# A change to a kernel

A Trainium2 kernel in raw Bass for eight cores. Each change is traced through the code before it is run; then its result is given, and at the end why.

## The reference

~~~python
import numpy as np
import jax
import jax.numpy as jnp
def _softmax(x, axis=-1):
    return jax.nn.softmax(x, axis=axis)
def _gelu(x):
    return jax.nn.gelu(x, approximate=True)
def _silu(x):
    return jax.nn.silu(x)
def _sigmoid(x):
    return jax.nn.sigmoid(x)
def _layernorm(x, axis=-1, eps=1e-5):
    m = jnp.mean(x, axis=axis, keepdims=True)
    v = jnp.var(x, axis=axis, keepdims=True)
    return (x - m) / jnp.sqrt(v + eps)
def _scatter_add(tgt, idx, src, axis=0):
    return tgt.at[idx].add(src)
def _segment_sum(src, seg, n):
    return jax.ops.segment_sum(src, seg, n)
kernel_name = 'mk_prb_d1_jaxref_1024_9348d3'
def setup_inputs(seed: int = 0):
    np.random.seed(seed)
    _w = jnp.asarray
    def _L0_attn_setup():
        import jax, jax.numpy as jnp
        import numpy as np
        import math
        D_MODEL, N_HEADS, D_K, D_C, D_HR = (1024, 8, 128, 32, 32)
        B, S = (4, 2048)
        key = jax.random.key(seed)
        ks = jax.random.split(key, 17)
        def lin(k, fan_in, fan_out):
            lim = 1.0 / math.sqrt(fan_in)
            kw, kb = jax.random.split(k)
            W = jax.random.uniform(kw, (fan_in, fan_out), jnp.float32, -lim, lim)
            b = jax.random.uniform(kb, (fan_out,), jnp.float32, -lim, lim)
            return (W, b)
        W_DQ, b_DQ = lin(ks[0], D_MODEL, D_C)
        W_UQ, b_UQ = lin(ks[1], D_C, N_HEADS * D_K)
        W_DKV, b_DKV = lin(ks[2], D_MODEL, D_C)
        W_UK, b_UK = lin(ks[3], D_C, N_HEADS * D_K)
        W_UV, b_UV = lin(ks[4], D_C, N_HEADS * D_K)
        W_QR, b_QR = lin(ks[5], D_C, N_HEADS * D_HR)
        W_KR, b_KR = lin(ks[6], D_MODEL, D_HR)
        W_O, b_O = lin(ks[7], N_HEADS * D_K, D_MODEL)
        h_t = jax.random.normal(ks[8], (B, S, D_MODEL), jnp.float32)
        return {'h_t': h_t, 'W_DQ': W_DQ, 'b_DQ': b_DQ, 'W_UQ': W_UQ, 'b_UQ': b_UQ, 'W_DKV': W_DKV, 'b_DKV': b_DKV, 'W_UK': W_UK, 'b_UK': b_UK, 'W_UV': W_UV, 'b_UV': b_UV, 'W_QR': W_QR, 'b_QR': b_QR, 'W_KR': W_KR, 'b_KR': b_KR, 'W_O': W_O, 'b_O': b_O}
    _L0_attn_in = _L0_attn_setup()
    def _L0_ffn_setup():
        import jax, jax.numpy as jnp
        import numpy as np
        B, T, D, E, FF, K = (4, 1024, 1024, 8, 2048, 2)
        SINKHORN_ITERS = 3
        def _sinkhorn(log_alpha, iters=SINKHORN_ITERS):
            for _ in range(iters):
                log_alpha = log_alpha - jax.nn.logsumexp(log_alpha, axis=-1, keepdims=True)
                log_alpha = log_alpha - jax.nn.logsumexp(log_alpha, axis=-2, keepdims=True)
            gates = jnp.exp(log_alpha)
            return gates / (jnp.sum(gates, axis=-1, keepdims=True) + 1e-08)
        key = jax.random.key(seed)
        ks = jax.random.split(key, 7)
        scale = 0.02
        return {'x': jax.random.normal(ks[0], (B, T, D), dtype=jnp.float32), 'router_w': jax.random.normal(ks[1], (E, D), dtype=jnp.float32) * scale, 'router_b': jnp.zeros((E,), dtype=jnp.float32), 'temperature': jnp.ones((1,), dtype=jnp.float32) * 0.5, 'wg': jax.random.normal(ks[2], (E, D, FF), dtype=jnp.float32) * scale, 'wp': jax.random.normal(ks[3], (E, D, FF), dtype=jnp.float32) * scale, 'wo': jax.random.normal(ks[4], (E, FF, D), dtype=jnp.float32) * scale}
    _L0_ffn_in = _L0_ffn_setup()
    _d = {
        "L0_attn_h_t": _L0_attn_in["h_t"],
        "L0_attn_W_DQ": _L0_attn_in["W_DQ"],
        "L0_attn_b_DQ": _L0_attn_in["b_DQ"],
        "L0_attn_W_UQ": _L0_attn_in["W_UQ"],
        "L0_attn_b_UQ": _L0_attn_in["b_UQ"],
        "L0_attn_W_DKV": _L0_attn_in["W_DKV"],
        "L0_attn_b_DKV": _L0_attn_in["b_DKV"],
        "L0_attn_W_UK": _L0_attn_in["W_UK"],
        "L0_attn_b_UK": _L0_attn_in["b_UK"],
        "L0_attn_W_UV": _L0_attn_in["W_UV"],
        "L0_attn_b_UV": _L0_attn_in["b_UV"],
        "L0_attn_W_QR": _L0_attn_in["W_QR"],
        "L0_attn_b_QR": _L0_attn_in["b_QR"],
        "L0_attn_W_KR": _L0_attn_in["W_KR"],
        "L0_attn_b_KR": _L0_attn_in["b_KR"],
        "L0_attn_W_O": _L0_attn_in["W_O"],
        "L0_attn_b_O": _L0_attn_in["b_O"],
        "L0_ffn_router_w": _L0_ffn_in["router_w"],
        "L0_ffn_router_b": _L0_ffn_in["router_b"],
        "L0_ffn_temperature": _L0_ffn_in["temperature"],
        "L0_ffn_wg": _L0_ffn_in["wg"],
        "L0_ffn_wp": _L0_ffn_in["wp"],
        "L0_ffn_wo": _L0_ffn_in["wo"],
    }
    _x0 = _d["L0_attn_h_t"]
    _d["L0_attn_h_t"] = jax.random.normal(jax.random.fold_in(jax.random.key(seed), 1), (8, 2048, 1024), dtype=_x0.dtype)
    del _x0
    return _d
def reference(L0_attn_h_t, L0_attn_W_DQ, L0_attn_b_DQ, L0_attn_W_UQ, L0_attn_b_UQ, L0_attn_W_DKV, L0_attn_b_DKV, L0_attn_W_UK, L0_attn_b_UK, L0_attn_W_UV, L0_attn_b_UV, L0_attn_W_QR, L0_attn_b_QR, L0_attn_W_KR, L0_attn_b_KR, L0_attn_W_O, L0_attn_b_O, L0_ffn_router_w, L0_ffn_router_b, L0_ffn_temperature, L0_ffn_wg, L0_ffn_wp, L0_ffn_wo):
    def _L0_attn_ref(h_t, W_DQ, b_DQ, W_UQ, b_UQ, W_DKV, b_DKV, W_UK, b_UK, W_UV, b_UV, W_QR, b_QR, W_KR, b_KR, W_O, b_O):
        import jax, jax.numpy as jnp
        import numpy as np
        import math
        D_MODEL, N_HEADS, D_K, D_C, D_HR = (1024, 8, 128, 32, 32)
        B, S = (4, 2048)
        b, s, _ = h_t.shape
        c_q = h_t @ W_DQ + b_DQ
        c_kv = h_t @ W_DKV + b_DKV
        q_c = (c_q @ W_UQ + b_UQ).reshape(b, s, N_HEADS, D_K).transpose(0, 2, 1, 3)
        k_c = (c_kv @ W_UK + b_UK).reshape(b, s, N_HEADS, D_K).transpose(0, 2, 1, 3)
        v_c = (c_kv @ W_UV + b_UV).reshape(b, s, N_HEADS, D_K).transpose(0, 2, 1, 3)
        q_r = (c_q @ W_QR + b_QR).reshape(b, s, N_HEADS, D_HR).transpose(0, 2, 1, 3)
        k_r = (h_t @ W_KR + b_KR)[:, None, :, :]
        k_r = jnp.broadcast_to(k_r, (b, N_HEADS, s, D_HR))
        q = jnp.concatenate([q_c, q_r], axis=-1)
        k = jnp.concatenate([k_c, k_r], axis=-1)
        scale = 1.0 / math.sqrt(D_K + D_HR)
        scores = jnp.einsum('bhsd,bhtd->bhst', q, k) * scale
        attn = jax.nn.softmax(scores, axis=-1)
        o = jnp.einsum('bhst,bhtd->bhsd', attn, v_c)
        o = o.transpose(0, 2, 1, 3).reshape(b, s, N_HEADS * D_K)
        return o @ W_O + b_O
    def _L0_ffn_ref(x, router_w, router_b, temperature, wg, wp, wo):
        import jax, jax.numpy as jnp
        import numpy as np
        B, T, D, E, FF, K = (4, 1024, 1024, 8, 2048, 2)
        SINKHORN_ITERS = 3
        def _sinkhorn(log_alpha, iters=SINKHORN_ITERS):
            for _ in range(iters):
                log_alpha = log_alpha - jax.nn.logsumexp(log_alpha, axis=-1, keepdims=True)
                log_alpha = log_alpha - jax.nn.logsumexp(log_alpha, axis=-2, keepdims=True)
            gates = jnp.exp(log_alpha)
            return gates / (jnp.sum(gates, axis=-1, keepdims=True) + 1e-08)
        temp = jnp.maximum(temperature, 0.1)
        scores = (jnp.einsum('btd,ed->bte', x, router_w) + router_b) / temp
        gates = _sinkhorn(scores)
        topk_vals, topk_idx = jax.lax.top_k(gates, K)
        topk_gates = topk_vals / (jnp.sum(topk_vals, axis=-1, keepdims=True) + 1e-08)
        g = jax.nn.relu(jnp.einsum('btd,edf->btef', x, wg))
        p = jnp.einsum('btd,edf->btef', x, wp)
        all_out = jnp.einsum('btef,efd->bted', g * p, wo)
        gathered = jnp.take_along_axis(all_out, topk_idx[..., None], axis=2)
        expert_out = jnp.sum(gathered * topk_gates[..., None], axis=2)
        return x + expert_out
    x = L0_attn_h_t
    xn = _layernorm(x, axis=-1)
    x = x + _L0_attn_ref(xn, L0_attn_W_DQ, L0_attn_b_DQ, L0_attn_W_UQ, L0_attn_b_UQ, L0_attn_W_DKV, L0_attn_b_DKV, L0_attn_W_UK, L0_attn_b_UK, L0_attn_W_UV, L0_attn_b_UV, L0_attn_W_QR, L0_attn_b_QR, L0_attn_W_KR, L0_attn_b_KR, L0_attn_W_O, L0_attn_b_O) + _L0_ffn_ref(xn, L0_ffn_router_w, L0_ffn_router_b, L0_ffn_temperature, L0_ffn_wg, L0_ffn_wp, L0_ffn_wo)
    return x
~~~

## The kernel

This version passes the check below. Parts that the changes do not touch are left out, as marked.

~~~python
import math
import contextlib
import numpy as np
import ml_dtypes
import concourse.bass as bass
import concourse.mybir as mybir
F32 = mybir.dt.float32
BF16 = mybir.dt.bfloat16
F16 = mybir.dt.float16
I32 = mybir.dt.int32
AF = mybir.ActivationFunctionType
ALU = mybir.AluOpType
AX = mybir.AxisListType
D = 1024
# ... lines 15 to 18 left out
E = 8
FF = 2048
EPS = 1e-5
SC = 1.0 / math.sqrt(DK + DHR)
CAP = 544
# ... lines 24 to 36 stand in the diff
             + ["t_pre", "t_tr", "t_pj", "t_tm", "t_q", "t_s", "t_pv", "t_uz", "t_gt", "t_wp",
# ... lines 38 to 44 stand in the diff
GPOS = {"A1": 0, "A2": 1, "P1": 2, "P2": 3, "A3": 4, "P3": 5, "A4": 6}
GLEN = 7
A5POS = 3 * GLEN
RKPOS = A5POS + 10
LSPOS = RKPOS + 6
def gate_steps(n):
    out = []
    if n < 3 * GLEN:
        for nm, o in GPOS.items():
            if n % GLEN == o:
                out.append((nm, n // GLEN))
    if n == A5POS:
        out.append(("A5", 0))
    if n == RKPOS:
        out.append(("RK", 0))
    if n == LSPOS:
        out.append(("LS", 0))
# ... lines 62 to 64 left out
    nv = len([x for x in V_TILES if x <= i])
    return nv, i + 1 - nv
UNIT_OF = {_e: _e + 1 for _e in range(7)}
# ... lines 68 to 73 stand in the diff
    if e not in UNIT_OF:
        return []
    return list(range(K1 if e == 0 else 0, 16))
def next_unit(e):
    return UNIT_OF.get(e + 1)
def projected(e, ft):
    if e % 2 == 0 or ft not in YFT:
        return []
    i = 4 * (e // 2) + 2 * YFT.index(ft)
    return [i, i + 1]
def plan():
    where, before, last, order = {}, {}, {}, [0, 1, 2, 3]
    def use(u, allowed):
        k = [x for x in order if x in allowed][0]
        order.remove(k)
        order.append(k)
# ... lines 90 to 108 left out
        for ft in range(16):
# ... lines 110 to 127 left out
def freed(use):
# ... lines 129 to 151 left out
    if k == "G":
        return "s_relu", 16 * i + use[2] + 1
    if k == "P":
        return "v_h", 16 * i + use[2] + 1
    if JORD[use[2]] == 4:
        return "v_er", 2 * i + 1
    return "v_ea", 5 * i + use[2] + 1
def build_nc(T):
    NT = T // 128
    NB = T // 512
    WHERE, BEFORE = plan()
    nc = bass.Bass("TRN2", target_bir_lowering=False)
    dx = nc.dram_tensor("x", [T, D], F32, kind="ExternalInput").ap()
    dy = nc.dram_tensor("y", [T, D], F32, kind="ExternalOutput").ap()
    dw = {}
    for nm, shp in [("wo_attn", [H * DK, D]), ("wg", [E, D, FF]), ("wp", [E, D, FF]), ("wexp", [E, FF, D]),
# ... lines 168 to 177 stand in the diff
        for nm, shp, dt in [
            ("cb", [128, 512], BF16), ("cf", [128, KW], F32), ("tok", [128, NT, 1], F32), ("io", [128, 5], F16), ("rb16", [128, 2 * NT], F16),
            ("wcat", [128, 8, 104], BF16),
            ("rbB", [128, 8], F32), ("tmpB", [128, 4], F32), ("epsc", [128, 1], F32),
            ("P96", [128, T], BF16), ("kk2", [128, T], BF16), ("ckt", [128, NT, 32], BF16),
            ("Gt", [128, 8, 64], BF16), ("gcst", [128, 8], BF16), ("wpr", [128, 2, D], BF16), ("c0", [1, D], BF16),
            ("qt", [128, 2, 2, 512], BF16), ("Eb", [128, 4, 1024], BF16),
            ("ucp", [128, 512], F32), ("zcp", [128, 512], F32), ("rz", [128, 512], F32),
# ... lines 186 to 193 stand in the diff
            ("rl", [128, 2, CAP], BF16),
        ]:
            S[nm] = en(nc.sbuf_tensor("s_" + nm, shp, dt)).ap()
        pb = en(nc.psum_tensor("psum8", [128, 4096], F32)).ap()
        pbf = pb.bitcast(BF16)
        m = {s: en(nc.semaphore("sem_" + s)) for s in SEM_NAMES}
# ... lines 200 to 202 left out
        for q, nm in enumerate(("eyeb", "onesb", "ltri")):
# ... lines 204 to 206 left out
        S["ec"] = S["cf"][:, KE:KE + 24].rearrange("p (k e) -> p k e", k=3)
        S["bcat"] = S["cf"][0:96, KB:KB + 1]
# ... lines 209 to 217 stand in the diff
        xbk = [S["xT"][:, :, 0:512], S["Eb"].rearrange("p a b -> p (a b)")[:, 0:4096].rearrange(
            "p (c t) -> p c t", c=8)]
        pre = S["yg"].rearrange("p a b -> p (a b)").bitcast(BF16)
# ... lines 221 to 224 left out
        lav = S["la"].rearrange("p (i e) -> p i e", e=8)
        gexv = S["gex"].rearrange("p (i e) -> p i e", e=8)
# ... lines 227 to 230 left out
        oh1 = S["oh"][:, 0, :].rearrange("p (i e) -> p i e", e=8)
        oh2 = S["oh"][:, 1, :].rearrange("p (i e) -> p i e", e=8)
        obh = S["yg"].rearrange("p a b -> p (a b)").bitcast(F16)[:, 0:4096].rearrange("p (b j) -> p b j", j=32)
# ... lines 234 to 238 left out
        gk = S["gk"].rearrange("p (i e) -> p i e", e=8)
# ... lines 240 to 258 left out
        def _(q):
# ... lines 260 to 263 left out
            q.dma_start(out=S["cb"], in_=dw["pb"]).then_inc(m["qc"], 16)
            q.dma_start(out=S["cf"], in_=dw["pk"][:, 0:KW]).then_inc(m["qc2"], 16)
            q.dma_start(out=wst, in_=dw["pk"][:, KW:KF].rearrange("p (k w) -> p k w", k=3)).then_inc(m["qc2"], 16)
            for i in range(2, XSLOTS):
                load_x(i)
# ... lines 269 to 280 stand in the diff
                    i = 4 * b + k
                    q.dma_start(out=yg[k], in_=dy[i * 128:(i + 1) * 128, :]).then_inc(m["al%d" % k], 16)
                for k in range(4):
                    i = 4 * b + k
                    q.wait_ge(m["v_y"], i + 1)
                    q.dma_start(out=dy[i * 128:(i + 1) * 128, :], in_=yg[k]).then_inc(m["as"], 16)
            q.wait_ge(m["yi"], 16 * NT)
            q.wait_ge(m["as"], 16 * NT)
            q.wait_ge(m["sc"], 80 * E)
            q.wait_ge(m["v_fl"], 1)
            bad = q.value_load(S["fl"][0:1, 1:2])
            with q.If(bad > 0):
                q.wait_ge(m["r_sl"], 8)
                q.dma_start(out=dxs2.rearrange("(j p) d -> p j d", p=128),
                            in_=rzr.unsqueeze(1).broadcast_to([128, E * REG // 128, D])).then_inc(m["r_z"], 16)
# ... lines 296 to 300 left out
                for b in range(E * 4):
# ... lines 302 to 305 left out
                    for j in range(4):
                        n = 4 * b + j
                        q.wait_ge(m["r_so"], n + 1)
                        q.dma_start(out=dor2[n * 128:(n + 1) * 128, :], in_=S["yg"][:, 0, :]).then_inc(m["r_st"], 16)
                for i in range(NT):
# ... lines 311 to 314 left out
                    q.dma_start(out=dy[i * 128:(i + 1) * 128, :], in_=rgx[:, 0, :]).then_inc(m["r_y"], 16)
                q.wait_ge(m["r_y"], 16 * NT)
        @block.gpsimd
        def _(g):
            g.memset(warm, 0.0).then_inc(m["p_wm"], 1)
            g.dma_start(out=pre[0:33, 0:4096], in_=dw["pw"]).then_inc(m["qk"], 16)
            g.dma_start(out=S["c0"], in_=dw["bo"].rearrange("(o d) -> o d", o=1)).then_inc(m["qk"], 16)
            g.dma_start(out=S["Gt"][64:97, :, 32:64], in_=dw["pq"].rearrange("p (h c) -> p h c", h=8)).then_inc(m["qk"], 16)
            def load_w(e, i):
                w = NW * e + i
                dst = ring[:, w % NW, :]
                if i < 8:
                    hf, gp, ch = i // 4, (i % 4) // 2, i % 2
                    if e >= 1:
                        g.wait_ge(m["t_p" if gp else "t_g"], 16 * (e - 1) + 8 * hf + 8)
                    src = dw["wp" if gp else "wg"][e, :, hf * 1024:(hf + 1) * 1024]
                    g.dma_start(out=dst.rearrange("p (c f) -> p c f", c=4),
                                in_=src.rearrange("(p c) f -> p c f", c=8)[:, 4 * ch:4 * ch + 4, :]).then_inc(m["w%d" % i], 16)
                else:
                    k = i - 8
                    if e >= 1:
                        if k < 3:
                            g.wait_ge(m["t_wf"], 3 * (e - 1) + k + 1)
                        else:
                            g.wait_ge(m["t_o"], 5 * e)
# ... lines 340 to 370 stand in the diff
                        g.wait_ge(m["yg%d" % j], 16 * (e + 1))
                g.wait_ge(m["v_ea"], 5 * e + q + 1)
                j = JORD[q]
                r = 128 if j < 4 else 32
                off = bass.IndirectOffsetOnAxis(ap=S["lsts"][0:r, 5 * e + j:5 * e + j + 1], axis=0)
                g.indirect_dma_start(out=dy, out_offset=off, in_=yg[j][0:r, :], in_offset=None,
                                     bounds_check=T - 1, oob_is_err=False).then_inc(m["sc"], 16)
            for i in range(NT):
                g.wait_ge(m["s_xn"], i + 1)
                g.tensor_scalar(xin[:, i % XSLOTS, :], xin[:, i % XSLOTS, :], S["rsd"][:, i, 1:2], S["nmr"][:, i:i + 1],
                                ALU.mult, ALU.add).then_inc(m["p_r"], 1)
                if i == 0:
                    g.wait_ge(m["qc"], 16)
                    g.tensor_copy(iobj, iob.unsqueeze(2).broadcast_to([128, 128, 32])).then_inc(m["p_mv"], 1)
                if i == 12:
                    g.wait_ge(m["x3"], 32)
                    load_w(0, 0)
                    load_w(0, 1)
            g.wait_ge(m["w0"], 16)
            load_w(0, 2)
            g.wait_ge(m["w1"], 16)
            load_w(0, 3)
            g.wait_ge(m["w2"], 16)
            g.wait_ge(m["yi"], 16 * NT)
            load_w(0, 4)
            load_w(0, 5)
            g.wait_ge(m["t_pj"], NB)
            g.wait_ge(m["v_tk"], 1)
            g.wait_ge(m["v_t"], 18)
            g.tensor_tensor(oev.rearrange("p (k i) e -> p k i e", k=2),
                            S["oh"].rearrange("p k (i e) -> p k i e", e=8),
                            S["tok"].unsqueeze(1).broadcast_to([128, 2, NT, 8]), ALU.mult).then_inc(m["p_mv"], 1)
            g.wait_ge(m["p_mv"], 2)
            g.wait_ge(m["v_g"], 40)
            g.tensor_tensor(obv[:, 0:NT, :].rearrange("p j (e a) -> p j e a", a=5),
# ... lines 406 to 431 stand in the diff
                if e + 1 < E:
                    for i in range(8, NW):
                        load_w(e + 1, i)
            g.wait_ge(m["v_fl"], 1)
            bad = g.value_load(S["fl"][0:1, 1:2])
            with g.If(bad > 0):
                g.wait_ge(m["r_z"], 16)
                for i in range(NT):
                    g.wait_ge(m["r_xn"], i + 1)
                    for k in range(2):
                        g.indirect_dma_start(out=dxs2, out_offset=bass.IndirectOffsetOnAxis(ap=rsl[:, k, i:i + 1], axis=0),
                                             in_=rxn, in_offset=None).then_inc(m["r_sc"], 16)
                for b in range(E * 4):
# ... lines 445 to 458 left out
                g.wait_ge(m["r_st"], 16 * E * 16)
                for i in range(NT):
                    if i >= 1:
                        g.wait_ge(m["r_vy"], i)
                    for k in range(2):
                        g.indirect_dma_start(out=rgg[:, k, :], out_offset=None, in_=dor2,
                                             in_offset=bass.IndirectOffsetOnAxis(ap=rsl[:, k, i:i + 1], axis=0)
                                             ).then_inc(m["r_g"], 16)
                    g.wait_ge(m["r_x"], 16 * (NT + i + 1))
                    g.tensor_scalar(rgx[:, 0, :], rgx[:, 0, :], S["rsd"][:, i, 1:2], S["nmr"][:, i:i + 1],
                                    ALU.mult, ALU.add).then_inc(m["r_pr"], 1)
        @block.tensor
        def _(t):
# ... lines 472 to 474 left out
            def prep_transposes():
                t.wait_ge(m["qk"], 3 * 16)
# ... lines 477 to 685 left out
            def up(e, ft, i, nm, sem):
                k = take((nm, e, ft))
                for c in range(8):
# ... lines 689 to 691 left out
                    wt = ring[:, wi, :].rearrange("p (c f) -> p c f", c=4)
# ... lines 693 to 696 left out
            def down(e, q):
                k = take(("O", e, q))
                j = JORD[q]
                for f in range(16):
# ... lines 701 to 704 left out
                    wt = ring[:, 8 + f // 4, :].rearrange("p (f d) -> p f d", f=4)
# ... lines 706 to 712 left out
            def down_rest(e, q):
                k = take(("O", e, q))
                for f4 in range(4):
                    wt = ring[:, 8 + f4, :].rearrange("p (f d) -> p f d", f=4)
# ... lines 717 to 761 left out
            with t.If(bad > 0):
                for b in range(E * 4):
# ... lines 764 to 771 left out
                    for ft in range(16):
# ... lines 773 to 777 left out
                        for i, sem in ((0, "r_tg"), (1, "r_tp")):
                            wt = rwc[:, i, :].rearrange("p (c f) -> p c f", c=8)
# ... lines 780 to 785 left out
                    for j in range(4):
# ... lines 787 to 789 left out
                        for f in range(16):
                            wt = rwc[:, 2 + f // 4, :].rearrange("p (f d) -> p f d", f=4)
# ... lines 792 to 834 left out
        def _(v):
# ... lines 836 to 961 left out
                done(v.tensor_tensor(S["selb"].rearrange("p (i e) -> p i e", e=8), oh1, oh2, ALU.add))
# ... lines 963 to 975 left out
            def ranks_of(k):
                o = k * 1024
                v.wait_ge(m["t_gt"], 10)
                rk = pb[:, o:o + 128].rearrange("p (i e) -> p i e", e=8)
                v.tensor_tensor(gexv, oh1, rk, ALU.mult).then_inc(m["v_g"], 1)
                v.tensor_tensor(lav, oh2, rk, ALU.mult).then_inc(m["v_g"], 1)
                v.tensor_copy(S["rk"], pb[:, o:o + 128]).then_inc(m["v_t"], 1)
                v.reduce_max(gs[0:1, 0, 7:8], pb[0:1, o + 512:o + 520], axis=AX.X).then_inc(m["v_t"], 1)
                r, a = S["rab"][:, 0], S["rab"][:, 1]
                v.wait_ge(m["v_g"], 32)
                v.reduce_sum(r[:, 0, :].unsqueeze(2), gexv, axis=AX.X).then_inc(m["v_g"], 1)
                v.reduce_sum(r[:, 1, :].unsqueeze(2), lav, axis=AX.X).then_inc(m["v_g"], 1)
                v.wait_ge(m["v_t"], 27)
                v.tensor_copy(S["fl"][0:1, 0:1], gs[0:1, 0, 7:8]).then_inc(m["v_t"], 1)
                v.wait_ge(m["v_g"], 34)
                v.tensor_scalar(a, r, 128.0, None, ALU.is_ge).then_inc(m["v_g"], 1)
                for q in range(3):
                    v.wait_ge(m["v_g"], 35 + q)
                    v.scalar_tensor_tensor(a, r, 128.0 * (q + 2), a, ALU.is_ge, ALU.add).then_inc(m["v_g"], 1)
# ... lines 995 to 1004 left out
                v.tensor_tensor(obh, iobj, rb.unsqueeze(1).broadcast_to([128, 128, 2 * NT]), ALU.is_equal
                                ).then_inc(m["v_ob"], 1)
                v.wait_ge(m["v_g"], 40)
                v.tensor_tensor(obv[:, NT:2 * NT, :].rearrange("p j (e a) -> p j e a", a=5),
                                oev[:, NT:2 * NT, :].unsqueeze(3).broadcast_to([128, NT, 8, 5]),
                                oa[:, NT:2 * NT, :].unsqueeze(2).broadcast_to([128, NT, 8, 5]), ALU.mult
                                ).then_inc(m["v_ob"], 1)
            def lists_of(k):
                o = k * 1024
                v.wait_ge(m["t_gt"], 11)
                v.tensor_scalar(S["lst"], pb[:, o:o + 40], -1.0, 0.0, ALU.add, ALU.max).then_inc(m["v_ls"], 1)
            def scatter_lists(k):
                o = k * 1024
                v.tensor_scalar(S["lz"], pb[:, o:o + 40], 0.0, float(2 * T), ALU.is_equal, ALU.mult).then_inc(m["v_ls"], 1)
# ... lines 1019 to 1029 stand in the diff
            def copy_unit(u):
                v.wait_ge(m["t_pv"], 16 * (u + 1))
                v.wait_ge(m["v_un"], u)
# ... lines 1033 to 1035 left out
            def finish_unit(u):
# ... lines 1037 to 1039 left out
                else:
                    v.wait_ge(m["s_uz"], 2)
                v.reciprocal(S["rz"], S["zcp"]).then_inc(m["v_rz"], 1)
                v.wait_ge(m["v_rz"], 2 * u + 1)
                v.tensor_tensor(S["un"][:, gg, qb * 512:(qb + 1) * 512], S["ucp"], S["rz"], ALU.mult
                                ).then_inc(m["v_un"], 1)
                v.reduce_max(S["zst"][:, u:u + 1], S["zcp"], axis=AX.X)
                v.tensor_reduce(S["zst"][:, 8 + u:9 + u], S["zcp"], axis=AX.X, op=ALU.min).then_inc(m["v_rz"], 1)
            def add_expert(e, q):
# ... lines 1049 to 1061 stand in the diff
                    v.scalar_tensor_tensor(yt, rs[0:32, :], w, yt, ALU.mult, ALU.add).then_inc(m["v_er"], 1)
                    v.wait_ge(m["v_er"], 2 * e + 2)
                    v.scalar_tensor_tensor(yt, rs[32:64, :], w, yt, ALU.mult, ALU.add).then_inc(m["v_ea"], 1)
            def add_projection(i):
                v.wait_ge(m["al%d" % (i % 4)], 16 * (i // 4 + 1))
                v.wait_ge(m["t_y"], i + 1)
                v.tensor_tensor(yg[i % 4], yg[i % 4], slot(WHERE[("Y", i)]), ALU.add).then_inc(m["v_y"], 1)
            def gating(n2):
                for nm, it in gate_steps(n2):
                    if nm == "A1":
                        v.wait_ge(m["s_g"], 4 * it + 1)
                        v.reduce_sum(gs[:, :, 1:2], gexv, axis=AX.X).then_inc(m["v_g"], 1)
                    if nm == "A2":
                        v.wait_ge(m["s_g"], 4 * it + 2)
                        v.tensor_tensor(lav, lav, gs[:, :, 2:3].broadcast_to([128, NT, 8]), ALU.subtract
                                        ).then_inc(m["v_g"], 1)
                        v.wait_ge(m["v_g"], 10 * it + 4)
                        v.reduce_max(cs[:, 0, :], laT, axis=AX.X).then_inc(m["v_g"], 1)
                    if nm == "P1":
                        o = WHERE[(nm, it)] * 1024
                        v.wait_ge(m["t_gt"], 3 * it + 1)
                        v.reduce_max(gs[0:8, 0, 3:4], pb[0:8, o:o + 128], axis=AX.X).then_inc(m["v_g"], 1)
                        v.wait_ge(m["v_g"], 10 * it + 6)
                        v.tensor_scalar(cs[0:8, 1, :], S["eyef"][0:8, 0:8], gs[0:8, 0, 3:4], None, ALU.mult
                                        ).then_inc(m["v_g"], 1)
                    if nm == "P2":
                        o = WHERE[(nm, it)] * 1024
                        v.wait_ge(m["t_gt"], 3 * it + 2)
                        v.tensor_tensor(lav, lav, pb[:, o:o + 8].unsqueeze(1).broadcast_to([128, NT, 8]),
                                        ALU.subtract).then_inc(m["v_g"], 1)
                    if nm == "A3":
                        v.wait_ge(m["s_g"], 4 * it + 3)
                        v.reduce_sum(cs[:, 2, :], gexT, axis=AX.X).then_inc(m["v_g"], 1)
                    if nm == "A4":
                        v.wait_ge(m["s_g"], 4 * it + 4)
                        v.tensor_tensor(lav, lav, cs[:, 3, :].unsqueeze(1).broadcast_to([128, NT, 8]),
                                        ALU.subtract).then_inc(m["v_g"], 1)
                        if it < 2:
# ... lines 1100 to 1105 stand in the diff
                        lists_of(WHERE[(nm, it)])
            def weights(i):
                k = WHERE[("W", i)]
                v.wait_ge(m["t_wp"], i + 1)
                if i < 2:
                    v.tensor_copy(S["wpr"][:, i, :], slot(k)).then_inc(m["v_pre"], 1)
                else:
                    v.wait_ge(m["qk"], 3 * 16)
                    for dh in range(2):
                        v.tensor_tensor(S["c0"][:, dh * 512:(dh + 1) * 512], bank(2 * k + dh)[0:1, :],
                                        S["c0"][:, dh * 512:(dh + 1) * 512], ALU.add).then_inc(m["v_pre"], 1)
# ... lines 1117 to 1132 left out
            def range_sums():
                v.reduce_max(cs[:, 0, 0:1], S["zst"][:, 0:8], axis=AX.X).then_inc(m["v_zf"], 1)
                v.tensor_reduce(cs[:, 0, 1:2], S["zst"][:, 8:16], axis=AX.X, op=ALU.min).then_inc(m["v_zf"], 1)
# ... lines 1136 to 1139 left out
                v.tensor_tensor(cs[:, 0, 3:4], cs[:, 0, 0:1], cs[:, 0, 2:3], ALU.add).then_inc(m["v_zf"], 1)
            def set_flag():
                v.tensor_scalar(gs[0:1, 0, 6:7], gs[0:1, 0, 7:8], float(CAP), None, ALU.is_gt).then_inc(m["v_fl2"], 1)
                v.wait_ge(m["t_zf"], 1)
                v.wait_ge(m["v_fl2"], 2)
# ... lines 1145 to 1153 stand in the diff
                    n = 16 * e + ft
                    v.wait_ge(m["s_relu"], n + 1)
                    v.wait_ge(m["t_p"], n + 1)
                    v.tensor_tensor(hT[:, ft, :].rearrange("p (a b) -> p a b", a=2),
                                    S["rl"][:, n % 2, :].rearrange("p (a b) -> p a b", a=2),
                                    slot(k).rearrange("p (a b) -> p a b", a=2)[:, :, 0:HC], ALU.mult
                                    ).then_inc(m["v_h"], 1)
                    if e == 0 and ft in WFT:
                        weights(WFT.index(ft))
                    for i in projected(e, ft):
                        add_projection(i)
                    if e + 1 == E and ft == 10:
                        range_sums()
                for q in range(5):
                    add_expert(e, q)
                    if q == 2 and next_unit(e) is not None:
                        evac_q(next_unit(e), WHERE[("Q", next_unit(e))])
# ... lines 1171 to 1176 stand in the diff
                        copy_unit(UNIT_OF[e])
                    if q == 2 and e in UNIT_OF:
                        finish_unit(UNIT_OF[e])
            v.wait_ge(m["v_fl"], 1)
            bad = v.value_load(S["fl"][0:1, 1:2])
            with v.If(bad > 0):
                v.wait_ge(m["sc"], 80 * E)
                v.memset(rzr, 0.0).then_inc(m["r_sl"], 1)
                v.memset(rrl, 1.0).then_inc(m["r_sl"], 1)
                v.tensor_tensor(gk, S["rk"].rearrange("p (i e) -> p i e", e=8),
                                S["ec"][:, 2:3, :].broadcast_to([128, NT, 8]), ALU.add).then_inc(m["r_sl"], 1)
                v.wait_ge(m["r_sl"], 3)
                v.tensor_tensor(gexv, oh1, gk, ALU.mult).then_inc(m["r_sl"], 1)
                v.tensor_tensor(lav, oh2, gk, ALU.mult).then_inc(m["r_sl"], 1)
                v.wait_ge(m["r_sl"], 5)
                v.reduce_sum(gs[:, :, 0:1], gexv, axis=AX.X).then_inc(m["r_sl"], 1)
                v.reduce_sum(gs[:, :, 1:2], lav, axis=AX.X).then_inc(m["r_sl"], 1)
                v.wait_ge(m["r_sl"], 7)
                v.tensor_copy(rsl.rearrange("p k i -> p i k"), gs[:, :, 0:2]).then_inc(m["r_sl"], 1)
                for b in range(E * 4):
# ... lines 1197 to 1200 left out
                    for ft in range(16):
# ... lines 1202 to 1204 left out
                        v.tensor_tensor(hT[:, ft, 0:512], S["rl"][:, 0, 0:512], bank(1), ALU.mult).then_inc(m["r_vh"], 1)
                for i in range(NT):
                    for h in range(H):
# ... lines 1208 to 1212 left out
                        v.reduce_max(rst[:, 0:1], pb[:, 0:T], axis=AX.X).then_inc(m["r_vz"], 1)
                        v.wait_ge(m["r_vz"], 2 * n + 1)
                        v.tensor_scalar(rst[:, 1:2], rst[:, 0:1], -SC, None, ALU.mult).then_inc(m["r_vm"], 1)
# ... lines 1216 to 1239 left out
        def _(s):
# ... lines 1241 to 1276 left out
            def exp(n2):
# ... lines 1278 to 1280 left out
                s.activation(out=S["Eb"][:, n2 % 4, :], in_=slot(WHERE[("S", n2)]), func=AF.Exp, scale=SC
                             ).then_inc(m["s_ex"], 1)
            def gating(n2):
                for nm, it in gate_steps(n2):
                    if nm == "A1":
                        s.wait_ge(m["v_g"], 10 * it + 2)
                        s.activation(out=S["gex"], in_=S["la"], func=AF.Exp).then_inc(m["s_g"], 1)
                    if nm == "A2":
                        s.wait_ge(m["v_g"], 10 * it + 3)
                        s.activation(out=gs[:, :, 2:3].squeeze(2), in_=gs[:, :, 1:2].squeeze(2), func=AF.Ln
                                     ).then_inc(m["s_g"], 1)
                    if nm == "A3":
                        s.wait_ge(m["v_g"], 10 * it + 8)
                        s.activation(out=S["gex"], in_=S["la"], func=AF.Exp).then_inc(m["s_g"], 1)
                    if nm == "A4":
                        o = WHERE[("P3", it)] * 1024
                        s.wait_ge(m["t_gt"], 3 * it + 3)
                        s.activation(out=cs[:, 3, :], in_=pb[:, o:o + 8], func=AF.Ln).then_inc(m["s_g"], 1)
                    if nm == "A5":
                        s.wait_ge(m["v_g"], 30)
                        s.activation(out=S["gex"], in_=S["la"], func=AF.Exp).then_inc(m["s_g"], 1)
            for n2 in range(32 + 2 * K1):
                exp(n2)
                gating(n2)
                if n2 == 33:
                    s.wait_ge(m["t_pv"], 16)
                    s.activation(out=S["ucp"], in_=bank(6), func=AF.Copy).then_inc(m["s_uz"], 1)
                    s.activation(out=S["zcp"], in_=bank(7), func=AF.Copy).then_inc(m["s_uz"], 1)
            for e in range(E):
                u = UNIT_OF.get(e)
                kts = key_tiles(e)
                for ft in range(16):
                    k = WHERE[("G", e, ft)]
                    n = 16 * e + ft
                    s.wait_ge(m["t_g"], n + 1)
                    if n >= 2:
                        s.wait_ge(m["v_h"], n - 1)
                    s.activation(out=S["rl"][:, n % 2, :].rearrange("p (a b) -> p a b", a=2),
                                 in_=slot(k).rearrange("p (a b) -> p a b", a=2)[:, :, 0:HC], func=AF.Relu
                                 ).then_inc(m["s_relu"], 1)
                    if ft < len(kts):
                        exp(32 * u + 2 * kts[ft])
                        exp(32 * u + 2 * kts[ft] + 1)
                q = JORD.index(4)
# ... lines 1325 to 1330 stand in the diff
            with s.If(bad > 0):
                s.wait_ge(m["r_sl"], 8)
# ... lines 1333 to 1338 left out
                for b in range(E * 4):
# ... lines 1340 to 1345 left out
                    for j in range(4):
# ... lines 1347 to 1350 left out
                        s.activation(out=S["yg"][:, 0, :], in_=pb[:, 2 * 512:4 * 512], func=AF.Copy).then_inc(m["r_so"], 1)
# ... lines 1352 to 1390 left out
def kernel(**inputs):
    from concourse.bass_utils import run_bass_kernel_spmd
    x = np.asarray(inputs["L0_attn_h_t"], np.float32)
    B, T, _ = x.shape
# ... lines 1395 to 1398 left out
~~~

## The check

Each version is built for the chip and then run in the instruction-level simulator with its race detector on. The run must end, and the outputs must be finite and agree with the reference within bounds. A version can fail by a data race, a semaphore race, a deadlock, NaN or inf, wrong values, a read of memory that it has not written, or a refusal by the build. The simulator fills memory that was never written with NaN and refuses most reads of bytes that still belong to an earlier tile.

## Change 1, to the kernel above

~~~diff
--- before.py
+++ after.py
@@ -24,13 +24,13 @@
 HC = CAP // 2
 REG = 2048
 ZMAX = 1e25
-ROWS = E * CAP
+RW = D + 2 * E
 NW = 12
 KB, KR, KT, KE, KV, KP, KI, KO, KW = 0, 1, 9, 10, 34, 50, 51, 179, 307
 KF = KW + 768
 BF = ml_dtypes.bfloat16
 XSLOTS = 12
-SEM_NAMES = (["qc", "qk", "qwo", "qc2", "xw", "xs", "yi", "wt", "wl", "sc", "as"]
+SEM_NAMES = (["qc", "qk", "qwo", "qc2", "xw", "xs", "yi", "wt", "sc", "as"]
              + ["x%d" % i for i in range(XSLOTS)]
              + ["al%d" % i for i in range(4)] + ["yg%d" % i for i in range(5)]
              + ["w%d" % i for i in range(NW)]
@@ -38,7 +38,7 @@
                 "t_x", "t_g", "t_p", "t_o", "t_wf", "t_y",
                 "v_pre", "v_st", "v_nm", "v_tr", "v_tm", "v_q", "v_uz", "v_rz", "v_un", "v_g", "v_t",
                 "v_h", "v_x", "v_ea", "v_y", "v_wt",  "v_zf", "v_wc", "v_rt", "v_ob", "v_ls", "p_mv", "p_wm", "v_tk", "s_tr", "v_fl", "v_fl2", "t_zf",
-                "s_sd", "s_xn", "s_pj", "s_ex", "s_g", "s_relu", "s_uz", "v_er", "s_rs", "p_r"]
+                "s_sd", "s_xn", "s_pj", "s_ex", "s_g", "s_relu", "s_uz", "v_er", "v_wl", "s_rs", "p_r"]
              + ["r_z", "r_x", "r_xn", "r_sc", "r_sl", "r_xs", "r_w", "r_wo", "r_tx", "r_vx", "r_tg", "r_tp", "r_sr", "r_vh",
                 "r_to", "r_so", "r_st", "r_tq", "r_vq", "r_ts", "r_vm", "r_se", "r_te", "r_ve", "r_tu", "r_vz",
                 "r_vu", "r_tn", "r_vn", "r_ty", "r_g", "r_pr", "r_vc", "r_vy", "r_y"])
@@ -68,6 +68,7 @@
 K1 = 8
 JORD = (0, 4, 1, 2, 3)
 XAT = ((0, 1), (), (2, 3), (4,), ())
+GFT = ((1, 2, 3, 4, 5), (10, 11, 12, 13, 14))
 WFT = (7, 8, 9)
 YFT = (5, 6)
 def key_tiles(e):
@@ -168,10 +169,9 @@
                     ("pw", [33, 4 * D]), ("pq", [33, H * DHR]), ("bo", [D]), ("pk", [128, KF])]:
         dw[nm] = nc.dram_tensor(nm, shp, F32, kind="ExternalInput").ap()
     dw["pb"] = nc.dram_tensor("pb", [128, 512], BF16, kind="ExternalInput").ap()
-    dxn = nc.dram_tensor("xn_rows", [T, D], BF16, kind="Internal").ap()
+    dxn = nc.dram_tensor("xn_rows", [T, RW // 2], I32, kind="Internal").ap()
     dxs2 = nc.dram_tensor("xs_all", [E * REG, D], BF16, kind="Internal").ap()
     dor2 = nc.dram_tensor("out_all", [E * REG, D], F32, kind="Internal").ap()
-    dwt = nc.dram_tensor("w_rows", [T, E], F32, kind="Internal").ap()
     with contextlib.ExitStack() as stack:
         en = stack.enter_context
         S = {}
@@ -186,8 +186,8 @@
             ("un", [128, 2, T], BF16), ("zst", [128, 16], F32),
             ("bst", [128, 4, 12], F32), ("mv", [128, NT, 2], F32), ("rsd", [128, NT, 2], F32), ("nmr", [128, NT], F32),
             ("la", [128, 128], F32), ("gex", [128, 128], F32), ("gs", [128, 16, 8], F32), ("cs", [128, 4, 8], F32),
-            ("oh", [128, 2, 128], F32), ("gk", [128, 128], F32), ("selb", [128, 128], BF16), ("rk", [128, 128], F32),
-            ("lst", [128, 40], I32), ("lsts", [128, 40], I32), ("lz", [128, 40], F32), ("wl", [128, 2, 5, E], F32),
+            ("oh", [128, 2, 128], F32), ("gk", [128, 128], F32), ("wr", [128, 128], F32), ("selb", [128, 128], BF16), ("rk", [128, 128], F32),
+            ("lst", [128, 40], I32), ("lsts", [128, 40], I32), ("lz", [128, 40], F32), ("wl", [128, 2, 5], F32),
             ("rab", [128, 2, 2, NT], F32), ("w12", [128, 2, NT], F32), ("cnt", [128, 8], BF16), ("fl", [1, 4], I32),
             ("xT", [128, 8, CAP], BF16), ("yg", [128, 4, D], F32),
             ("moe", [128, 16 * D], BF16), ("ring", [128, NW, 4096], BF16),
@@ -209,9 +209,10 @@
         wst = S["un"][:, 1, :].bitcast(F32)[:, 0:768].rearrange("p (k w) -> p k w", k=3)
         xn = S["moe"].rearrange("p (i d) -> p i d", i=NT)
         hT = S["moe"][:, 0:16 * CAP].rearrange("p (f t) -> p f t", f=16)
-        xsb = S["moe"][:, 16 * CAP:16 * CAP + 5 * D].rearrange("p (j d) -> p j d", j=5)
+        xsb = S["moe"][:, 16 * CAP:16 * CAP + 5 * RW].rearrange("p (j d) -> p j d", j=5)
+        xsw = S["moe"][:, 16 * CAP:16 * CAP + 5 * RW].bitcast(F32).rearrange("p (j d) -> p j d", j=5)[:, :, D // 2:]
         yg = [S["yg"][:, j, :] for j in range(4)]
-        yg.append(S["moe"][:, 16 * CAP + 5 * D:16 * CAP + 7 * D].bitcast(F32))
+        yg.append(S["moe"][:, 16 * CAP + 5 * RW:16 * CAP + 5 * RW + 2 * D].bitcast(F32))
         rs = S["moe"][0:64, 16 * CAP:16 * CAP + 2 * D].bitcast(F32)
         WO = ring[:, 8:10, :].rearrange("p a (c d) -> p (a c) d", d=D)
         xin = ring[:, 4:10, :].rearrange("p a b -> p (a b)").bitcast(F32).rearrange("p (s d) -> p s d", s=XSLOTS)
@@ -269,12 +270,13 @@
             for i in range(NT):
                 q.wait_ge(m["p_r"], i + 1)
                 q.dma_start(out=dy[i * 128:(i + 1) * 128, :], in_=xin[:, i % XSLOTS, :]).then_inc(m["yi"], 16)
-                q.dma_start(out=dxn[i * 128:(i + 1) * 128, :], in_=xn[:, i, :]).then_inc(m["xw"], 16)
+                q.dma_start(out=dxn[i * 128:(i + 1) * 128, 0:D // 2], in_=xn[:, i, :].bitcast(I32)).then_inc(m["xw"], 16)
                 if i + XSLOTS < NT:
                     q.wait_ge(m["yi"], 16 * (i + 1))
                     load_x(i + XSLOTS)
             q.wait_ge(m["v_wt"], 3)
-            q.dma_start(out=dwt.rearrange("(i p) e -> p i e", p=128), in_=gexv).then_inc(m["wt"], 16)
+            q.dma_start(out=dxn.rearrange("(i p) w -> p i w", p=128)[:, :, D // 2:],
+                        in_=S["wr"].bitcast(I32).rearrange("p (i w) -> p i w", i=NT)).then_inc(m["wt"], 16)
             for b in range(NB):
                 q.wait_ge(m["sc"], 80 * (2 * b + 1))
                 for k in range(4):
@@ -340,31 +342,26 @@
                     src = dw["wexp"][e, k * 512:(k + 1) * 512, :]
                     g.dma_start(out=dst.rearrange("p (f d) -> p f d", f=4),
                                 in_=src.rearrange("(f p) d -> p f d", p=128)).then_inc(m["w%d" % i], 16)
-            def gather_x(e):
-                if e >= 1:
+            def gather_x(e, j):
+                if j == 0 and e >= 1:
                     g.wait_ge(m["t_x"], 5 * e)
-                if e >= 2:
+                    g.wait_ge(m["v_wl"], 2 * e)
+                if j == 0 and e >= 2:
                     g.wait_ge(m["v_ea"], 5 * (e - 2) + 2)
-                for j in range(5):
-                    r = 128 if j < 4 else 32
-                    g.indirect_dma_start(out=xsb[0:r, j, :], out_offset=None, in_=dxn,
-                                         in_offset=bass.IndirectOffsetOnAxis(ap=S["lst"][0:r, 5 * e + j:5 * e + j + 1], axis=0)
-                                         ).then_inc(m["xs"], 16)
-            def gather_y(e):
-                if e >= 1:
+                r = 128 if j < 4 else 32
+                off = bass.IndirectOffsetOnAxis(ap=S["lst"][0:r, 5 * e + j:5 * e + j + 1], axis=0)
+                g.indirect_dma_start(out=xsb[0:r, j, :].bitcast(I32), out_offset=None, in_=dxn, in_offset=off
+                                     ).then_inc(m["xs"], 16)
+            def gather_y(e, q):
+                if q == 0 and e >= 1:
                     g.wait_ge(m["sc"], 80 * e)
-                if e % 2 == 1:
+                if q == 0 and e % 2 == 1:
                     g.wait_ge(m["as"], 64 * (e // 2 + 1))
-                for j in JORD:
-                    r = 128 if j < 4 else 32
-                    off = bass.IndirectOffsetOnAxis(ap=S["lst"][0:r, 5 * e + j:5 * e + j + 1], axis=0)
-                    g.indirect_dma_start(out=S["wl"][0:r, e % 2, j, :], out_offset=None, in_=dwt, in_offset=off
-                                         ).then_inc(m["wl"], 16)
-                for j in JORD:
-                    r = 128 if j < 4 else 32
-                    off = bass.IndirectOffsetOnAxis(ap=S["lst"][0:r, 5 * e + j:5 * e + j + 1], axis=0)
-                    g.indirect_dma_start(out=yg[j][0:r, :], out_offset=None, in_=dy, in_offset=off
-                                         ).then_inc(m["yg%d" % j], 16)
+                j = JORD[q]
+                r = 128 if j < 4 else 32
+                off = bass.IndirectOffsetOnAxis(ap=S["lst"][0:r, 5 * e + j:5 * e + j + 1], axis=0)
+                g.indirect_dma_start(out=yg[j][0:r, :], out_offset=None, in_=dy, in_offset=off
+                                     ).then_inc(m["yg%d" % j], 16)
             def scatter_y(e, q):
                 if q == 0:
                     for j in range(5):
@@ -406,26 +403,34 @@
                             oev[:, 0:NT, :].unsqueeze(3).broadcast_to([128, NT, 8, 5]),
                             oa[:, 0:NT, :].unsqueeze(2).broadcast_to([128, NT, 8, 5]), ALU.mult).then_inc(m["p_mv"], 1)
             g.wait_ge(m["xw"], NT * 16)
+            g.wait_ge(m["wt"], 16)
             g.wait_ge(m["v_ls"], 1)
-            gather_x(0)
+            for j in range(5):
+                gather_x(0, j)
             g.dma_start(out=WO, in_=dw["wo_attn"].rearrange("(c p) d -> p c d", p=128)).then_inc(m["qwo"], 16)
             load_w(0, 6)
             load_w(0, 7)
             load_w(0, 10)
             load_w(0, 11)
-            g.wait_ge(m["t_wp"], 3)
-            load_w(0, 8)
-            load_w(0, 9)
-            g.wait_ge(m["wt"], 16)
-            g.wait_ge(m["v_ls"], 3)
-            gather_y(0)
             for e in range(E):
+                xft, yft = (GFT[1], GFT[0]) if e in (2, 4, 6) else GFT
+                for ft in range(16):
+                    if ft == 8 and e + 1 < E:
+                        for i in range(4):
+                            load_w(e + 1, i)
+                    if e == 0 and ft == 9:
+                        g.wait_ge(m["t_wp"], 3)
+                        load_w(0, 8)
+                        load_w(0, 9)
+                        g.wait_ge(m["v_ls"], 3)
+                    if ft in xft and e + 1 < E:
+                        g.wait_ge(m["t_g"], 16 * e + ft)
+                        gather_x(e + 1, xft.index(ft))
+                    if ft in yft:
+                        g.wait_ge(m["t_g"], 16 * e + ft)
+                        gather_y(e, yft.index(ft))
                 if e + 1 < E:
-                    gather_x(e + 1)
-                if e >= 1:
-                    gather_y(e)
-                if e + 1 < E:
-                    for i in range(8):
+                    for i in range(4, 8):
                         load_w(e + 1, i)
                 for q in range(5):
                     scatter_y(e, q)
@@ -1019,11 +1024,13 @@
                 v.wait_ge(m["v_ls"], 2)
                 v.scalar_tensor_tensor(S["lsts"], pb[:, o:o + 40], -1.0, S["lz"], ALU.add, ALU.add).then_inc(m["v_ls"], 1)
             def weight_rows():
-                for k, (oh, dst) in enumerate(((oh1, gexv), (oh2, lav))):
+                wr = S["wr"].rearrange("p (i e) -> p i e", e=8)
+                v.wait_ge(m["v_t"], 25)
+                for k, (oh, dst) in enumerate(((oh1, wr), (oh2, gk))):
                     v.tensor_tensor(dst, oh, S["w12"][:, k, :].unsqueeze(2).broadcast_to([128, NT, 8]), ALU.mult
                                     ).then_inc(m["v_wt"], 1)
                 v.wait_ge(m["v_wt"], 2)
-                v.tensor_tensor(gexv, gexv, lav, ALU.add).then_inc(m["v_wt"], 1)
+                v.tensor_tensor(wr, wr, gk, ALU.add).then_inc(m["v_wt"], 1)
             def evac_q(u, k):
                 v.wait_ge(m["t_q"], u + 1)
                 v.tensor_copy(S["qt"][:, u % 2, :, :].rearrange("p a b -> p (a b)"), slot(k)).then_inc(m["v_q"], 1)
@@ -1049,13 +1056,13 @@
                 j = JORD[q]
                 ps = slot(WHERE[("O", e, q)])
                 v.wait_ge(m["t_o"], 5 * e + q + 1)
-                v.wait_ge(m["wl"], 80 * (e + 1))
+                v.wait_ge(m["v_wl"], 2 * e + 2)
                 v.wait_ge(m["yg%d" % j], 16 * (e + 1))
                 if j < 4:
-                    v.scalar_tensor_tensor(yg[j], ps, S["wl"][:, e % 2, j, e:e + 1], yg[j], ALU.mult, ALU.add
+                    v.scalar_tensor_tensor(yg[j], ps, S["wl"][:, e % 2, j:j + 1], yg[j], ALU.mult, ALU.add
                                            ).then_inc(m["v_ea"], 1)
                 else:
-                    w, yt = S["wl"][0:32, e % 2, j, e:e + 1], yg[j][0:32, :]
+                    w, yt = S["wl"][0:32, e % 2, j:j + 1], yg[j][0:32, :]
                     v.wait_ge(m["s_rs"], e + 1)
                     v.tensor_tensor(rs, rs, ps[0:64, :], ALU.add).then_inc(m["v_er"], 1)
                     v.wait_ge(m["v_er"], 2 * e + 1)
@@ -1100,6 +1107,7 @@
                             d1(it + 1)
                     if nm == "A5":
                         top2()
+                        weight_rows()
                     if nm == "RK":
                         ranks_of(WHERE[(nm, it)])
                     if nm == "LS":
@@ -1145,9 +1153,12 @@
                 v.tensor_tensor(gs[0:1, 0, 5:6], gs[0:1, 0, 6:7], bank(6)[0:1, 0:1], ALU.add).then_inc(m["v_fl2"], 1)
                 v.wait_ge(m["v_fl2"], 3)
                 v.tensor_scalar(S["fl"][0:1, 1:2], gs[0:1, 0, 5:6], 1.0, None, ALU.min).then_inc(m["v_fl"], 1)
+            def slot_weights(e):
+                v.tensor_copy(S["wl"][:, e % 2, 0:4].unsqueeze(2), xsw[:, 0:4, e:e + 1]).then_inc(m["v_wl"], 1)
+                v.tensor_copy(S["wl"][0:32, e % 2, 4:5], xsw[0:32, 4, e:e + 1]).then_inc(m["v_wl"], 1)
             for j in range(5):
                 evac_rows(0, j)
-            weight_rows()
+            slot_weights(0)
             for e in range(E):
                 for ft in range(16):
                     k = WHERE[("P", e, ft)]
@@ -1171,6 +1182,8 @@
                     if e + 1 < E:
                         for j in XAT[q]:
                             evac_rows(e + 1, j)
+                            if j == 0:
+                                slot_weights(e + 1)
                     elif q == 0:
                         set_flag()
                     if q == 0 and e in UNIT_OF:
@@ -1325,6 +1338,7 @@
                 s.wait_ge(m["t_o"], 5 * e + q + 1)
                 if e + 1 < E:
                     s.wait_ge(m["t_x"], 5 * (e + 1) + 2)
+                    s.wait_ge(m["v_wl"], 2 * (e + 2))
                 s.activation(out=rs, in_=slot(WHERE[("O", e, q)])[64:128, :], func=AF.Copy).then_inc(m["s_rs"], 1)
             s.wait_ge(m["v_fl"], 1)
             bad = s.value_load(S["fl"][0:1, 1:2])
~~~

### Trace

1. Hunks in order.
- Constants: `ROWS` goes and `RW = D + 2 * E` = 1040 comes. Semaphore `wl` goes, `v_wl` comes, so the total is unchanged. `GFT` is added.
- DRAM: `dxn` becomes [T, 520] I32; `dwt` goes.
- SBUF: `wr` [128,128] F32 is added; `wl` shrinks to [128,2,5].
- Views: `xsb` has pitch 1040, `xsw` is its F32 tail, `yg[4]` moves.
- Sync queue: rows go to columns 0:512 of `dxn`, weights to 512:520.
- Pool: `gather_x(e, j)` and `gather_y(e, q)` are split and spread over `ft`; the `wl` gathers go; `load_w(e+1, 0..3)` is issued at `ft == 8`; a `wt` wait precedes `gather_x(0, j)`.
- Vector: `weight_rows` runs after `top2()` on `wr` and `gk`; `slot_weights` is new; `add_expert` waits `v_wl`.
- Scalar: one more wait before `rs` is written.

2. Space. Growth is 512 − 280 = 232 bytes per partition. All tensor lines are printed with the diff. The large ones are ring 98304, moe 32768, yg 16384, xT 8704, Eb 8192, un 8192; P96, kk2, wpr and qt 4096 each; rl 2176; c0, ucp, zcp and rz 2048 each: 199296. The rest: cb 1024, cf 1228, tok 64, io 10, rb16 64, wcat 1664, rbB/tmpB/epsc 52, ckt 1024, Gt 1024, gcst 16, zst 64, bst/mv/rsd/nmr 512, la/gex/gs/cs 1664, oh 1024, gk/wr/rk 1536, selb 256, lst/lsts/lz 480, wl 40, rab/w12/cnt/fl 416: 12162. The total is 211458 against about 208 KiB (the Trainium skill's SBUF page: 224 KiB less 16 KiB). Rounding the odd sizes to 32 bytes adds under 200. It fits.

3. Views in `moe`, 16384 elements wide. `hT` ends at 8704. `xsb` covers 8704 to 13904. `yg[4]` covers 13904 to 15952, below 16384. `xsw`: 5200 bf16 is 2600 F32, five rows of 520, and `[:, :, 512:]` leaves 8 weights. Every slot starts at an even bf16 index (8704 + 1040j), so the I32 and F32 views are aligned.
Are the overlaid `xn` tiles new? `xsb` formerly ended at 13824, inside tile 13 (13312 to 14335), and still ends there. `yg[4]` still ends in tile 15. No new tile is covered.

4. DRAM rows. `dxn[..., 0:D // 2]` takes `xn[:, i, :].bitcast(I32)`, [128,512] both sides. The weight store has [128,16,8] both sides. All are I32 to I32, so no cast is asked of the sync queue. Does the gather read an unwritten column? Pool waits `xw` at `NT * 16` and `wt` at 16 before `gather_x(0, j)`. Both are full counts, which by the Trainium skill's DMA page means the data has landed. All 520 columns of all rows are written.

5. Can the new `wt` wait hang? Sync reaches `wait_ge(m["v_wt"], 3)` after its `p_r` loop; all `p_r` increments are issued by Pool earlier in its queue. `v_wt` reaches 3 in `weight_rows`, called at A5, which is step 21, before the lists at 37. Vector needs nothing from Pool's `gather_x(0)` by then.
Is `v_t` 25 reachable there? `ranks_of` adds two increments and then waits 27, so exactly 25 precede it. The definitions of `top2` are partly left out; no printed gating step between A5 and RK increments `v_t`, so 25 is what has accumulated when A5's work completes.

6. Operands of `weight_rows`. `oh1`, `oh2` and `w12` are read after `v_t` 25. The writer of `w12` is in left out lines; it cannot be settled beyond that wait. `gk` is overwritten: its only other printed use is the fallback, which writes it first. `wr` is written by two instructions with a wait `v_wt` 2 between, and never again, so the store reading it is safe. The old call overwrote `gexv`; now `ranks_of` uses `gexv` with no pending DMA reader.

7. `slot_weights`. For e+1 it runs after `evac_rows(e + 1, 0)`, while it reads slots 0 to 3 and rows 0:32 of slot 4. Has every gather landed? `evac_rows` and the PE wait on `xs` are left out. All five gathers increment one `xs`, and only the full 80 count is a sound wait. Nothing printed shows a partial one; this remains the unseen point. Shapes: [128,4,1] to [128,4,1] and [32,1] to [32,1], two increments each.
`wl` parity: `slot_weights(e+1)` at q=0 of e writes half (e+1)%2, last read by `add_expert(e-1, 4)`, which is complete by the `yg0` wait of `add_expert(e, 0)`: that gather follows `sc` 80e, and those scatters waited `v_ea` 5e. `add_expert(e)` waits `2 * e + 2`, exactly the increments through `slot_weights(e)`. The RAW dependency is waited for.

8. `rs` against `xsb`. `rs` covers 8704 to 10752, slot 0 with its weights (9728 to 9744) and slot 1 up to its element 1008. Could Scalar overwrite slot 0's weights before they are read? It waits `v_wl` at `2 * (e + 2)`: for e=0 that is 4, after `slot_weights(1)`. Slot 1's weights begin at 10768, outside `rs`. Slot 1's data is covered by `t_x` 5(e+1)+2. Does this wait cycle? Vector issues `slot_weights(1)` in q=0, before `add_expert(0, 1)` waits `s_rs`. No cycle. At e=7 neither wait exists.

9. `gather_x(e+1, 0)` overwrites `xsb`. At e=0 it waits `t_x` 5 and `v_wl` 2. At e=3 it is `gather_x(4)`: `t_x` 20, `v_wl` 8, `v_ea` 12, that is `add_expert(2, 1)` done with `rs`. At e=6: `t_x` 35, `v_wl` 14, `v_ea` 27. All are met before `down(e)` of the same e. Later j follow in the Pool sequencer after those waits. The reads by PE and Vector are both covered.

10. `gather_y`. e=0: `ft` 10 to 14, after `yi` and `v_ls` 3. e=1: at ft 10 it waits `sc` 80 and `as` 64. Sync's b=0 needs `sc` 80 and `v_y` 4, made at e=1, ft 5 and 6; so ft 10 waits on earlier work only. Were the gather at ft 1, it would also only block Pool. e=2: ft 1 to 5, waits `sc` 160; projection block 0's stores were waited for at e=1, and block 1 starts only at `sc` 240. e=7: `as` 256 from b=3, at ft 5 and 6. `yg` and `dy` stay ordered.

11. Weight loads. `load_w(e + 1, 0..3)` at ft 8 waits `t_g` 16e+8 for slots 0 and 1 and `t_p` 16e+8 for slots 2 and 3; these hold the half `hf` = 0, used for ft 0 to 7. Does PE need anything behind it on Pool? For e=0, `w6` and `w7` are issued before the loop; `w8` and `w9` come at ft 9 after `t_wp` 3, whose products belong to `WFT` 7, 8, 9, and are needed only by `down(0)`. For e=3, chunks 4 to 7 were issued before `scatter_y(2, 0)` and 8 to 11 after it. Chunks 4 to 7 now wait 16e+16, before the scatters, as required. No cycle appears.

12. Last users. With `gather_y` no longer fetching weights, no printed line waits `wl`; none names `dwt` or `ROWS`. The PE transposes of `xsb` are left out; a view of width 1040 there would be the other unseen hazard.

13. Forecast. No certain fault was found. The riskiest new access is `slot_weights` reading the five tails, protected against `rs` by `s.wait_ge(m["v_wl"], 2 * (e + 2))` and against the next gather by `g.wait_ge(m["v_wl"], 2 * e)`. What remains is the unseen `xs` wait, then `w12`. A pass is expected.

Verdict before the run: it passes the check (chance of passing: 82 in 100).

### Result

The version passed the check. It also gave the right result on a Trainium2 chip.

## Why change 1 passed

A near version produced NaN or inf:

~~~text
NonfiniteError: s_wr has 19 nan elements, 0.0579833984375%
~~~

From that version to this one:

~~~diff
--- before.py
+++ after.py
@@ -170,5 +170,5 @@
         dw[nm] = nc.dram_tensor(nm, shp, F32, kind="ExternalInput").ap()
     dw["pb"] = nc.dram_tensor("pb", [128, 512], BF16, kind="ExternalInput").ap()
-    dxn = nc.dram_tensor("xn_rows", [T, RW], BF16, kind="Internal").ap()
+    dxn = nc.dram_tensor("xn_rows", [T, RW // 2], I32, kind="Internal").ap()
     dxs2 = nc.dram_tensor("xs_all", [E * REG, D], BF16, kind="Internal").ap()
     dor2 = nc.dram_tensor("out_all", [E * REG, D], F32, kind="Internal").ap()
@@ -271,11 +271,11 @@
                 q.wait_ge(m["p_r"], i + 1)
                 q.dma_start(out=dy[i * 128:(i + 1) * 128, :], in_=xin[:, i % XSLOTS, :]).then_inc(m["yi"], 16)
-                q.dma_start(out=dxn[i * 128:(i + 1) * 128, 0:D], in_=xn[:, i, :]).then_inc(m["xw"], 16)
+                q.dma_start(out=dxn[i * 128:(i + 1) * 128, 0:D // 2], in_=xn[:, i, :].bitcast(I32)).then_inc(m["xw"], 16)
                 if i + XSLOTS < NT:
                     q.wait_ge(m["yi"], 16 * (i + 1))
                     load_x(i + XSLOTS)
             q.wait_ge(m["v_wt"], 3)
-            q.dma_start(out=dxn.rearrange("(i p) w -> p i w", p=128)[:, :, D:RW],
-                        in_=S["wr"].bitcast(BF16).rearrange("p (i w) -> p i w", i=NT)).then_inc(m["wt"], 16)
+            q.dma_start(out=dxn.rearrange("(i p) w -> p i w", p=128)[:, :, D // 2:],
+                        in_=S["wr"].bitcast(I32).rearrange("p (i w) -> p i w", i=NT)).then_inc(m["wt"], 16)
             for b in range(NB):
                 q.wait_ge(m["sc"], 80 * (2 * b + 1))
@@ -346,9 +346,10 @@
                 if j == 0 and e >= 1:
                     g.wait_ge(m["t_x"], 5 * e)
+                    g.wait_ge(m["v_wl"], 2 * e)
                 if j == 0 and e >= 2:
                     g.wait_ge(m["v_ea"], 5 * (e - 2) + 2)
                 r = 128 if j < 4 else 32
                 off = bass.IndirectOffsetOnAxis(ap=S["lst"][0:r, 5 * e + j:5 * e + j + 1], axis=0)
-                g.indirect_dma_start(out=xsb[0:r, j, :], out_offset=None, in_=dxn, in_offset=off
+                g.indirect_dma_start(out=xsb[0:r, j, :].bitcast(I32), out_offset=None, in_=dxn, in_offset=off
                                      ).then_inc(m["xs"], 16)
             def gather_y(e, q):
~~~

The easiest place to break is the new source of the weight store. `weight_rows` leaves finite F32 values in `S["wr"]`, [128, 128]. The near version stored them through `S["wr"].bitcast(BF16)`, which has 128 × 256 = 32768 elements. The message's 19 NaN elements are 19 / 32768 = 0.05798%, exactly its percentage, so the bf16 count is what it reports.

A finite F32 splits into two half-words, and the low one holds arbitrary mantissa bits. Some of these have an all-ones bf16 exponent. With two nonzero weights for each of 2048 tokens there are 4096 such low halves, and about 1 in 256, or 16, would have that exponent. So 19 is likely this effect, not missing data.

The passing version stores `S["wr"].bitcast(I32)` into an I32 `dxn`, and gathers into `xsb[0:r, j, :].bitcast(I32)`. An integer has no NaN, and the bytes are unchanged. `xsw` reads them back as F32.

The rule, that a float operand is checked for finiteness under its access dtype, is read from the message's element count and from the pass with the I32 views; the message does not state it. The code supplies the dtypes. A same-dtype copy moves bytes, so harm on the chip is unlikely; no chip run of the near version is shown.

The added `g.wait_ge(m["v_wl"], 2 * e)` guards the weight tails against the next gather. The message does not concern it.

The trace in hindsight. The forecast was right. Step 4 came nearest: it noted the same-size I32 views and "All are I32 to I32, so no cast is asked of the sync queue". It took them only as a cast and coverage matter, and never asked what F32 weight bytes look like under a bf16 view, which is the risk the near version met. Steps 8 and 9 closed the `rs` and regather hazards correctly, with `v_wl` 4 for e=0 and 8 for `gather_x(4)`. Steps 6, 7 and 12 rested on left-out lines: the writer of `w12`, the `xs` wait and the PE view of `xsb`. The simulator pass shows no fault in these on its run, and the chip result was also right.

To carry over. When F32 data is packed into rows beside bf16 data and moved by DMA, check the dtype under which each transfer views the bytes: this checker reports NaN in a bf16 view of finite F32 values, while an I32 view of the same bytes passes.
